# A change to a kernel

A Trainium2 kernel in Tile for eight cores. Each change is traced through the code before it is run; then its result is given, and at the end why.

## The inputs

From the reference program:

~~~python
kernel_name = 'mk_conv_preact_d2_conv_nhwc512_r2_5e03ec'
_drawn_inputs = setup_float32
def setup_float32(seed: int=0):
    np.random.seed(seed)
    _w = jnp.asarray
    def _rec_inputs():
        import jax
        import jax.numpy as jnp
        _gk = jax.random.key(0)
        x = -0.0003929 + 0.9999 * jax.random.normal(jax.random.fold_in(_gk, 1), (8, 32, 32, 256), jnp.float32)
        return x
    x = _rec_inputs()
    def _L0_conv_setup():
        import jax, jax.numpy as jnp
        import numpy as np
        DIM = 256
        NUM_HEADS = 8
        B, NW, W = (8, 32, 32)
        key = jax.random.key(0)
        k1, k2, k3 = jax.random.split(key, 3)
        x = jax.random.normal(k1, (B, NW, W, DIM), dtype=jnp.float32)
        w_qkv = jax.random.normal(k2, (DIM, 3 * DIM), dtype=jnp.float32) * DIM ** (-0.5)
        w_proj = jax.random.normal(k3, (DIM, DIM), dtype=jnp.float32) * DIM ** (-0.5)
        b_proj = jnp.zeros((DIM,), dtype=jnp.float32)
        return {'x': x, 'w_qkv': w_qkv, 'w_proj': w_proj, 'b_proj': b_proj}
    _L0_conv_all = _L0_conv_setup()
    _L0_conv_in = {k: v for k, v in _L0_conv_all.items() if k in ('w_qkv', 'w_proj', 'b_proj')}
    del _L0_conv_all
    def _L1_conv_setup():
        import jax, jax.numpy as jnp
        import numpy as np
        key = jax.random.key(0)
        k1, k2, k3, k4, k5 = jax.random.split(key, 5)
        B, H, W, C = (4, 32, 32, 256)
        ratio = 8
        d = C // ratio
        x = jax.random.normal(k1, (B, H, W, C), dtype=jnp.float32)
        Wq = jax.random.normal(k2, (C, d), dtype=jnp.float32) * np.sqrt(2.0 / C)
        Wk = jax.random.normal(k3, (C, d), dtype=jnp.float32) * np.sqrt(2.0 / C)
        Wv = jax.random.normal(k4, (C, C), dtype=jnp.float32) * np.sqrt(2.0 / C)
        gamma = jax.random.normal(k5, (1,), dtype=jnp.float32)
        return {'x': x, 'Wq': Wq, 'Wk': Wk, 'Wv': Wv, 'gamma': gamma}
    _L1_conv_all = _L1_conv_setup()
    _L1_conv_in = {k: v for k, v in _L1_conv_all.items() if k in ('Wq', 'Wk', 'Wv', 'gamma')}
    del _L1_conv_all
    return {'x': x, 'L0_conv_w_qkv': _L0_conv_in['w_qkv'], 'L0_conv_w_proj': _L0_conv_in['w_proj'], 'L0_conv_b_proj': _L0_conv_in['b_proj'], 'L1_conv_Wq': _L1_conv_in['Wq'], 'L1_conv_Wk': _L1_conv_in['Wk'], 'L1_conv_Wv': _L1_conv_in['Wv'], 'L1_conv_gamma': _L1_conv_in['gamma']}
def setup_float32(seed=0):
    import zlib
    import numpy as np
    out = dict(_drawn_inputs(seed))
    spreads = {'L0_conv_b_proj': (0.0, 0.1)}
    factors = {}
    for name, (base, spread) in spreads.items():
        noise = np.random.default_rng([zlib.crc32(name.encode()), seed]).standard_normal(out[name].shape)
        drawn = base * np.exp(spread * noise) if base else spread * noise
        out[name] = jnp.asarray(drawn.astype(out[name].dtype))
    for name, factor in factors.items():
        out[name] = (out[name] * factor).astype(out[name].dtype)
    return out
def setup_inputs():
    return {k: jnp.asarray(v).astype(jnp.bfloat16) for k, v in setup_float32(0).items()}
~~~

## The kernel

This version passes the check below.

~~~python
import ml_dtypes
import numpy as np
from concourse import mybir
import concourse.bass as bass
from concourse.libnrt import PhysicalAddress, get_dma_mask_from_physical, logical_to_physical_core_id
BF = mybir.dt.bfloat16
F32 = mybir.dt.float32
U32 = mybir.dt.uint32
ALU = mybir.AluOpType
ACTF = mybir.ActivationFunctionType
AX = mybir.AxisListType
ENG = mybir.EngineType
ALLCORES = ("core_a", "core_b", "hbm")
def input_shard_spec():
    return {"x": (ALLCORES, None, None, None)}
def _consts():
    eye = np.eye(128, dtype=np.float32)
    blk32 = np.kron(np.eye(4), np.ones((32, 32))).astype(np.float32)
    eyex = np.repeat(np.tile(np.eye(32, dtype=np.float32), (4, 1)), 16, axis=1)
    cb = np.concatenate([eye, blk32, eyex], axis=1).astype(ml_dtypes.bfloat16)
    grp = np.kron(np.eye(16), np.ones((8, 8))).astype(np.float32) / (8 * 1024.0)
    e2 = np.zeros((128, 1), np.float32)
    e2[32] = e2[96] = 1.0
    mask = np.kron(np.eye(4), np.ones((32, 1))).astype(np.float32)
    cf = np.concatenate([grp, e2, mask], axis=1).astype(np.float32)
    return cb, cf
def kernel(tc, ins, outs):
    nc = tc.nc
    x, out = ins["x"], outs[0]
    T, C, H = 8, 256, 4
    SCALE = 32 ** -0.5
    xv = x.rearrange("b h w c -> (b h w) c").rearrange("(t p) c -> p t c", p=128)
    ov = out.rearrange("b h w c -> b (h w) c").rearrange("b (t p) c -> p b t c", p=128)
    cb, cf = _consts()
    cb_d = nc.inline_tensor(cb, name="const_bf")
    cf_d = nc.inline_tensor(cf, name="const_f32")
    with tc.sbuf_pool(name="sb", bufs=1) as sb, tc.sbuf_pool(name="wk", bufs=3) as wk, \
            tc.manual_schedule(engines={ENG.PE}):
        x_sb = sb.tile([128, T, C], BF, name="x_sb")
        wqkv = sb.tile([128, 2, 768], BF, name="wqkv")
        wpr = sb.tile([128, 8, 256], BF, name="wpr")
        wq1 = sb.tile([128, 2, 2, 64], BF, name="wq1")
        wk1 = sb.tile([128, 2, 2, 64], BF, name="wk1")
        wv1 = sb.tile([128, 2, 256], BF, name="wv1")
        cbt = sb.tile([128, 768], BF, name="cbt")
        cft = sb.tile([128, 133], F32, name="cft")
        b_bc = sb.tile([128, 256], BF, name="b_bc")
        gam = sb.tile([128, 1], BF, name="gam")
        gamf = sb.tile([128, 1], F32, name="gamf")
        ident, bones, eyex = cbt[:, 0:128], cbt[:, 128:256], cbt[:, 256:768]
        hones = cbt[:, 128:256].rearrange("p (h k) -> p h k", k=32)[:, :, 0]
        grpm, e2c, hmask = cft[:, 0:128], cft[:, 128:129], cft[:, 129:133]
        warm = sb.tile([128, 512], BF, name="warm")
        ones1 = sb.tile([128, 1], BF, name="ones1")
        vbd = [sb.tile([128, 16, 128, 2], BF, name=f"vbd{i}") for i in range(2)]
        kbd = [sb.tile([128, 32, 4, 32], BF, name=f"kbd{i}") for i in range(2)]
        v1 = sb.tile([128, T, 257], BF, name="v1")
        x1 = sb.tile([128, T, 2, 129], BF, name="x1")
        xb = sb.tile([128, T, C], F32, name="xb")
        nc.sync.dma_start(out=x_sb[:, 0:4], in_=xv[:, 0:4])
        nc.scalar.dma_start(out=x_sb[:, 4:8], in_=xv[:, 4:8])
        nc.sync.dma_start(out=cbt[:, 0:128], in_=cb_d[:, 0:128])
        nc.scalar.dma_start(out=cft[:], in_=cf_d[:, :])
        nc.sync.dma_start(out=wqkv[:], in_=ins["L0_conv_w_qkv"].rearrange("(k p) d -> p k d", p=128))
        nc.scalar.preload_act_table_set("natural_log_exp_and_others")
        nc.vector.memset(warm[:].bitcast(U32), 0)
        nc.vector.memset(ones1[:], 1.0)
        nc.gpsimd.memset(wq1[:].bitcast(U32), 0)
        nc.gpsimd.memset(wk1[:].bitcast(U32), 0)
        for i in range(2):
            nc.gpsimd.memset(vbd[i][:].bitcast(U32), 0)
        nc.gpsimd.memset(v1[:, :, 256:257], 1.0)
        nc.gpsimd.memset(x1[:, :, :, 128:129], 1.0)
        nc.sync.dma_start(out=cbt[:, 128:768], in_=cb_d[:, 128:768])
        nc.sync.dma_start(out=b_bc[:], in_=ins["L0_conv_b_proj"][:].unsqueeze(0).broadcast_to([128, 256]))
        for h in range(H):
            nc.sync.dma_start(out=wpr[32 * h:32 * h + 32], in_=ins["L0_conv_w_proj"].rearrange("(q d) c -> d q c", d=32))
        nc.sync.dma_start(out=wv1[:], in_=ins["L1_conv_Wv"].rearrange("(k p) d -> p k d", p=128))
        for r in range(2):
            nc.sync.dma_start(out=wq1[:, :, r, 0:32], in_=ins["L1_conv_Wq"].rearrange("(k p) d -> p k d", p=128))
            nc.sync.dma_start(out=wk1[:, :, r, 0:32], in_=ins["L1_conv_Wk"].rearrange("(k p) d -> p k d", p=128))
        nc.sync.dma_start(out=gam[:], in_=ins["L1_conv_gamma"][:].unsqueeze(0).broadcast_to([128, 1]))
        for t in (0, 1, 2, 3, 4, 5):
            nc.gpsimd.tensor_tensor(out=xb[:, t], in0=x_sb[:, t], in1=b_bc[:], op=ALU.add)
        nc.gpsimd.tensor_copy(gamf[:], gam[:])
        def heat(wps, n):
            for i in range(n):
                nc.tensor.matmul(wps[:], lhsT=warm[:, 0:128], rhs=warm[:], start=True, stop=True)
        def gn_stats(g, pool, tag, fill):
            st = sb.tile([128, 4], F32, name=f"st{tag}")
            nc.vector.tensor_scalar(out=st[:, 0:2], in0=g[:, :, 128], scalar1=-1.0, scalar2=None, op0=ALU.mult)
            for ck in range(2):
                junk = wk.tile([128, 128], BF, name="junk")
                nc.vector.scalar_tensor_tensor(out=junk[:], in0=g[:, ck, 0:128], scalar=1.0, in1=ident, op0=ALU.mult,
                                               op1=ALU.mult, accum_out=st[:, 2 + ck:3 + ck])
            fill(0)
            pg = pool.tile([128, 4], F32, name="pg", tag="pa" if tag == "a" else "ps")
            nc.tensor.matmul(pg[:], lhsT=grpm, rhs=st[:], start=True, stop=True)
            fill(1)
            nm = sb.tile([128, 2], F32, name=f"nm{tag}")
            nc.vector.tensor_copy(nm[:], pg[:, 0:2])
            m2 = sb.tile([128, 2], F32, name=f"m2{tag}")
            nc.vector.tensor_tensor(out=m2[:], in0=nm[:], in1=nm[:], op=ALU.mult)
            var = sb.tile([128, 2], F32, name=f"var{tag}")
            nc.vector.scalar_tensor_tensor(out=var[:], in0=pg[:, 2:4], scalar=1e-5, in1=m2[:], op0=ALU.add, op1=ALU.subtract)
            lnv = sb.tile([128, 2], F32, name=f"lnv{tag}")
            nc.scalar.activation(out=lnv[:], in_=var[:], func=ACTF.Ln)
            rstd = sb.tile([128, 2], F32, name=f"rstd{tag}")
            nc.scalar.activation(out=rstd[:], in_=lnv[:], func=ACTF.Exp, scale=-0.5)
            nb = sb.tile([128, 1], F32, name=f"nb{tag}")
            nc.scalar.activation(out=nb[:], in_=nm[:, 1:2], func=ACTF.Copy, scale=rstd[:, 1:2])
            return rstd, nm, nb
        def norm_evac(hT, psT, stats):
            rstd, nm, nb = stats
            for ck, hf, e in ((0, 0, "v"), (1, 0, "a"), (0, 1, "v"), (1, 1, "v")):
                sl = slice(hf * 512, hf * 512 + 512)
                if e == "v":
                    nc.vector.tensor_scalar(out=hT[:, ck, sl], in0=psT[ck][hf][:], scalar1=nm[:, ck:ck + 1],
                                            scalar2=rstd[:, ck:ck + 1], op0=ALU.add, op1=ALU.mult)
                else:
                    nc.scalar.activation(out=hT[:, ck, sl], in_=psT[ck][hf][:], func=ACTF.Identity, scale=rstd[:, ck:ck + 1], bias=nb[:])
        hT = sb.tile([128, 2, 1024], BF, name="hT")
        kT = sb.tile([128, 2, 1024], BF, name="kT")
        vT = [sb.tile([128, 16, 32, 2], BF, name=f"vT{i}") for i in range(2)]
        vX = [sb.tile([128, 16, 32, 2], BF, name=f"vX{i}") for i in range(2)]
        qT = sb.tile([128, 2, 1024], BF, name="qT")
        oT = [sb.tile([128, 8, 2, 16, 4], BF, name=f"oT{i}") for i in range(2)]
        h1T = sb.tile([128, 2, 1024], BF, name="h1T")
        q_aug = sb.tile([128, 1024], BF, name="q_aug")
        kS = sb.tile([128, 1024], BF, name="kS")
        with tc.psum_pool(name="psA", bufs=4, reuse_waits="tile") as ps:
            wps = ps.tile([128, 512], F32, name="wps", tag="pa")
            heat(wps, 6)
            g0 = ps.tile([128, 2, 129], F32, name="g0", tag="pa")
            xps = [[ps.tile([128, 512], BF, name=f"xT{ck}{hf}", tag="ps") for hf in range(2)] for ck in range(2)]
            for t in range(T):
                for ck in range(2):
                    blk = x_sb[:, t, ck * 128:ck * 128 + 128]
                    nc.tensor.matmul(g0[:, ck, 0:128], lhsT=blk, rhs=blk, start=(t == 0 and ck == 0), stop=(t == T - 1), skip_group_check=True)
                    nc.tensor.matmul(g0[:, ck, 128:129], lhsT=blk, rhs=ones1[:], start=False, stop=(t == T - 1), skip_group_check=True)
            def fill0(k):
                for t in range(T):
                    nc.tensor.transpose(xps[k][t // 4][:, t % 4 * 128:t % 4 * 128 + 128], x_sb[:, t, k * 128:k * 128 + 128], ident)
                if k:
                    heat(wps, 5)
            norm_evac(hT, xps, gn_stats(g0, ps, "a", fill0))
            def proj(base, hg, hf):
                p = ps.tile([128, 512], F32, name="pq", tag="pa")
                for ck in range(2):
                    nc.tensor.matmul(p[:], lhsT=wqkv[:, ck, base + hg * 128:base + hg * 128 + 128],
                                     rhs=hT[:, ck, hf * 512:hf * 512 + 512], start=(ck == 0), stop=(ck == 1))
                return p
            def evac(o, i, e):
                if e == "a":
                    nc.scalar.copy(out=o, in_=i)
                else:
                    nc.vector.tensor_copy(o, i)
            def v_unit(hg, hf, e):
                p = proj(512, hg, hf)
                evac(vT[hg][:, hf * 8:hf * 8 + 8].rearrange("p w k v -> p w v k"),
                     p[:].rearrange("p (w v k) -> p w v k", v=2, k=32), e)
            def v_block(hg):
                nc.vector.transpose(out=vX[hg][:].rearrange("p w k v -> p (w k v)").bitcast(F32),
                                    in_=vT[hg][:].rearrange("p w k v -> p (w k v)").bitcast(F32))
                for h in range(H):
                    (nc.sync, nc.gpsimd)[h % 2].dma_start(out=vbd[hg][32 * h:32 * h + 32, :, 32 * h:32 * h + 32, :], in_=vX[hg][32 * h:32 * h + 32])
            def k_unit(hg, hf, e):
                evac(kT[:, hg, hf * 512:hf * 512 + 512], proj(256, hg, hf)[:], e)
            def q_unit(hg, hf, e):
                evac(qT[:, hg, hf * 512:hf * 512 + 512], proj(0, hg, hf)[:], e)
            def k_mask(hg, w0, nw, hs=range(H)):
                kk = kT[:, hg, w0 * 32:(w0 + nw) * 32].rearrange("p (w k) -> p w k", k=32)
                for h in hs:
                    nc.vector.tensor_scalar(out=kbd[hg][:, w0:w0 + nw, h], in0=kk, scalar1=hmask[:, h:h + 1], scalar2=None, op0=ALU.mult)
            B = [dict() for _ in range(4)]
            def S(b):
                hg, w0 = b // 2, (b % 2) * 16
                s = B[b]["s"] = ps.tile([128, 32, 16], F32, name="s", tag="ps")
                for g in range(16):
                    w = w0 + g
                    nc.tensor.matmul(s[:, :, g], lhsT=kbd[hg][:, w].rearrange("p h k -> p (h k)"), rhs=qT[:, hg, w * 32:w * 32 + 32],
                                     start=(g == 0), stop=False, skip_group_check=True)
            def MX(b):
                m = B[b]["m"] = wk.tile([128, 16], BF, name="m")
                nc.vector.tensor_reduce(out=m[:], in_=B[b]["s"][:].rearrange("p q g -> p g q"), axis=AX.X, op=ALU.max, apply_transpose=True, negate=True)
            def DD(b):
                D = B[b]["D"] = wk.tile([128, 32, 16], BF, name="D")
                nc.vector.tensor_tensor(out=D[:], in0=eyex.rearrange("p (q g) -> p q g", g=16),
                                        in1=B[b]["m"][:].unsqueeze(1).broadcast_to([128, 32, 16]), op=ALU.mult)
            def DM(b):
                nc.tensor.matmul(B[b]["s"][:].rearrange("p a b -> p (a b)"), lhsT=bones, rhs=B[b]["D"][:].rearrange("p a b -> p (a b)"),
                                 start=False, stop=True, skip_group_check=True)
            def EX(b):
                PT = B[b]["PT"] = wk.tile([128, 512], BF, name="PT")
                nc.scalar.activation(out=PT[:], in_=B[b]["s"][:].rearrange("p a b -> p (a b)"), func=ACTF.Exp, scale=SCALE)
            def RS(b):
                s2 = B[b]["s"][:].rearrange("p a b -> p (a b)")
                for c in range(4):
                    nc.tensor.matmul(s2[:, 4 * c:4 * c + 4], lhsT=B[b]["PT"][:, 128 * c:128 * c + 128], rhs=hones, start=True, stop=True)
            def RI(b):
                ri = B[b]["rc"] = wk.tile([128, 16], BF, name="rc")
                with nc.allow_low_precision("softmax denominators"):
                    nc.vector.reciprocal(ri[:], B[b]["s"][:].rearrange("p a b -> p (a b)")[:, 0:16])
            def PO(b):
                B[b]["o"] = ps.tile([128, 512], F32, name="o", tag="ps")
            def RB(b, n=0):
                r = B[b]["r"] = ps.tile([128, 512], F32, name="r", tag="pa" if b < 2 else "ps")
                heat(r, n)
                for c in range(4):
                    for h in range(H):
                        nc.tensor.matmul(r[32 * h:32 * h + 32, 128 * c:128 * c + 128],
                                         lhsT=B[b]["rc"][:, 4 * c + h:4 * c + h + 1].broadcast_to([128, 32]), rhs=ident, start=True, stop=True)
            def CP(b):
                rinv = B[b]["ri"] = wk.tile([128, 512], BF, name="rinv")
                nc.scalar.copy(out=rinv[:], in_=B[b]["r"][:])
            def LN(b):
                r = B[b]["r"] = ps.tile([128, 512], F32, name="r", tag="ps")
                nc.tensor.matmul(r[:], lhsT=bones, rhs=B[b]["PT"][:], start=True, stop=True)
                lnr = wk.tile([128, 512], F32, name="lnr")
                nc.scalar.activation(out=lnr[:], in_=r[:], func=ACTF.Ln)
                rinv = B[b]["ri"] = wk.tile([128, 512], F32, name="rinvf")
                nc.scalar.activation(out=rinv[:], in_=lnr[:], func=ACTF.Exp, scale=-1.0)
            def PV(b):
                hg, w0 = b // 2, (b % 2) * 16
                o = B[b]["o"]
                o3 = o[:].rearrange("p (q g) -> p q g", g=16)
                p3 = B[b]["PT"][:].rearrange("p (q g) -> p q g", g=16)
                for g in range(16):
                    w = w0 + g
                    nc.tensor.matmul(o3[:, :, g], lhsT=vbd[hg][:, w // 2, :, w % 2], rhs=p3[:, :, g], start=True, stop=True)
            def OE(b):
                hg, hf = b // 2, b % 2
                nc.vector.tensor_tensor(out=oT[hg][:, :, hf].rearrange("p ql g qh -> p qh ql g"),
                                        in0=B[b]["o"][:].rearrange("p (qh ql g) -> p qh ql g", ql=8, g=16),
                                        in1=B[b]["ri"][:].rearrange("p (qh ql g) -> p qh ql g", ql=8, g=16), op=ALU.mult)
            PP = {}
            def PR(hg):
                pp = PP[hg] = [None] * H
                for h in (2, 3, 0, 1):
                    pp[h] = ps.tile([128, 256], F32, name="pp", tag=("pa", "ps")[hg])
                for h in range(2, H if hg else 2):
                    nc.tensor.matmul(PP[hg][h][:], lhsT=ident, rhs=x_sb[:, 4 * hg + h, :], start=True, stop=False, skip_group_check=True)
                    nc.tensor.matmul(PP[hg][h][:], lhsT=ident, rhs=b_bc[:], start=False, stop=False, skip_group_check=True)
            def PJ(hg):
                for q in range(8):
                    for h in range(H):
                        pr = slice(32 * h, 32 * h + 32)
                        nc.tensor.matmul(PP[hg][h][:], lhsT=oT[hg][pr, q].rearrange("p f g qh -> p (f g qh)"), rhs=wpr[pr, q, :],
                                         start=(q == 0 and (h < 2 or hg == 0)), stop=(q == 7), skip_group_check=True)
            def XE(hg):
                for h in (0, 2, 1, 3):
                    t = 4 * hg + h
                    dst = x1[:, t, :, 0:128]
                    src = PP[hg][h][:].rearrange("p (k c) -> p k c", k=2)
                    if h >= 2 and hg:
                        nc.scalar.copy(out=dst, in_=src)
                    else:
                        nc.vector.tensor_tensor(out=dst, in0=src, in1=xb[:, t].rearrange("p (k c) -> p k c", k=2), op=ALU.add)
            G1 = {}
            def GN2(hg):
                if hg == 0:
                    G1["g"] = ps.tile([128, 2, 129], F32, name="g1", tag="pa")
                for t in (4 * hg, 4 * hg + 2, 4 * hg + 1, 4 * hg + 3):
                    for ck in range(2):
                        nc.tensor.matmul(G1["g"][:, ck, :], lhsT=x1[:, t, ck, 0:128], rhs=x1[:, t, ck, :], start=(t == 0 and ck == 0),
                                         stop=(t == T - 1), skip_group_check=True)
            with tc.manual_schedule(engines={ENG.DVE, ENG.Activation}):
                k_unit(0, 0, "a")
                q_unit(0, 0, "a")
                k_mask(0, 0, 16)
                k_unit(0, 1, "a")
                v_unit(0, 0, "a")
                S(0)
                k_mask(0, 16, 16, (0, 1))
                MX(0)
                v_unit(0, 1, "a")
                q_unit(0, 1, "a")
                k_mask(0, 16, 16, (2,))
                DD(0)
                k_mask(0, 16, 16, (3,))
                k_unit(1, 0, "a")
                DM(0)
                EX(0)
                v_block(0)
                S(1)
                MX(1)
                v_unit(1, 0, "a")
                k_mask(1, 0, 16, (0,))
                v_unit(1, 1, "a")
                DD(1)
                k_mask(1, 0, 16, (1,))
                v_block(1)
                q_unit(1, 0, "a")
                k_mask(1, 0, 16, (2, 3))
                k_unit(1, 1, "a")
                RS(0)
                DM(1)
                EX(1)
                RI(0)
                q_unit(1, 1, "a")
                S(2)
                k_mask(1, 16, 16)
                RB(0)
                MX(2)
                CP(0)
                RS(1)
                RI(1)
                S(3)
                DD(2)
                PO(0)
                PV(0)
                MX(3)
                DM(2)
                EX(2)
                RB(1)
                CP(1)
                PO(1)
                PV(1)
                DD(3)
                DM(3)
                EX(3)
                OE(0)
                LN(2)
                PO(2)
                PV(2)
                OE(1)
                RS(3)
                RI(3)
                PO(3)
                PV(3)
                RB(3)
                CP(3)
                PR(0)
                OE(2)
                PJ(0)
                PR(1)
                OE(3)
                XE(0)
                PJ(1)
                GN2(0)
                XE(1)
                GN2(1)
            x1ps = [[ps.tile([128, 512], BF, name=f"x1T{ck}{hf}", tag=("ps", "pa")[hf]) for hf in range(2)] for ck in range(2)]
            wp1 = ps.tile([128, 512], F32, name="wp1", tag="pa")
            def fill1(k):
                for t in range(T):
                    nc.tensor.transpose(x1ps[k][t // 4][:, t % 4 * 128:t % 4 * 128 + 128], x1[:, t, k, 0:128], ident)
                if k:
                    heat(wp1, 6)
            norm_evac(h1T, x1ps, gn_stats(G1["g"], ps, "b", fill1))
        SCH = [(128 * i, 128) for i in range(8)]
        NS = len(SCH)
        mine = [sb.tile([128, n // 128, C], BF, name=f"mine{c}") for c, (i0, n) in enumerate(SCH)]
        every = [sb.tile([128, 8, n // 128, C], BF, name=f"every{c}") for c, (i0, n) in enumerate(SCH)]
        with tc.psum_pool(name="psS", bufs=2, reuse_waits="tile") as psS, tc.psum_pool(name="psB", bufs=2, reuse_waits="tile") as psB:
            negm = sb.tile([128, 8], BF, name="negm")
            pm = sb.tile([128, 2], F32, name="pm")
            PT1 = [wk.tile([128, 8, 128], BF, name="PT1") for c in range(8)]
            def KQ(w1, dst, c0, c1, q, parts, tag="st"):
                p = psB.tile([128, 512], F32, name="pk", tag=tag)
                for ck in range(2):
                    nc.tensor.matmul(p[:, 0:c1 - c0], lhsT=w1[:, ck].rearrange("p r c -> p (r c)"), rhs=h1T[:, ck, c0:c1], start=(ck == 0), stop=(ck == 1))
                n = (c1 - c0) // len(parts)
                for i, e in enumerate(parts):
                    o, src = dst[:, c0 + i * n:c0 + i * n + n], p[:, i * n:i * n + n]
                    if q and e == "a":
                        nc.scalar.activation(out=o, in_=src, func=ACTF.Identity, bias=e2c)
                    elif q:
                        nc.vector.tensor_scalar(out=o, in0=src, scalar1=e2c, scalar2=None, op0=ALU.add)
                    else:
                        evac(o, src, e)
            VP = {}
            def VM(i, ts):
                if i not in VP:
                    VP[i] = psS.tile([128, 4, 256], F32, name="s1")
                for t in ts:
                    for ck in range(2):
                        nc.tensor.matmul(VP[i][:, t, :], lhsT=h1T[:, ck, (4 * i + t) * 128:(4 * i + t) * 128 + 128], rhs=wv1[:, ck, :],
                                         start=(ck == 0), stop=(ck == 1))
            def VE(i, t0, n, e):
                dst, src = v1[:, 4 * i + t0:4 * i + t0 + n, 0:256], VP[i][:, t0:t0 + n]
                if e == "a":
                    nc.scalar.activation(out=dst, in_=src, func=ACTF.Copy, scale=gamf[:])
                else:
                    nc.vector.tensor_scalar(out=dst, in0=src, scalar1=gamf[:], scalar2=None, op0=ALU.mult)
            SS = {}
            def S1(it):
                s = SS[it] = psS.tile([128, 1024], F32, name="s1")
                for hf in range(2):
                    pr = slice(64 * hf, 64 * hf + 64)
                    nc.tensor.matmul(s[:, hf * 512:hf * 512 + 512], lhsT=kS[pr, it * 128:it * 128 + 128],
                                     rhs=q_aug[pr, hf * 512:hf * 512 + 512], start=True, stop=True)
            def M1(it):
                nc.vector.tensor_reduce(out=negm[:, it:it + 1], in_=SS[it][:], axis=AX.X, op=ALU.max, negate=True)
            def S0(hf):
                s = psB.tile([128, 512], F32, name="s0", tag="b")
                if hf == 0:
                    SS[0] = s
                pr = slice(64 * hf, 64 * hf + 64)
                nc.tensor.matmul(s[:], lhsT=kS[pr, 0:128], rhs=q_aug[pr, hf * 512:hf * 512 + 512], start=True, stop=True)
                nc.vector.tensor_reduce(out=pm[:, hf:hf + 1], in_=s[:], axis=AX.X, op=ALU.max, negate=True)
                if hf:
                    nc.vector.tensor_tensor(out=negm[:, 0:1], in0=pm[:, 0:1], in1=pm[:, 1:2], op=ALU.min)
            def MR(it):
                sl = slice(it * 128, it * 128 + 128)
                mr = SS[it][:, 0:128]
                nc.tensor.matmul(mr, lhsT=negm[:, it:it + 1].broadcast_to([128, 128]), rhs=ident, start=True, stop=True)
                for r in range(2):
                    nc.scalar.copy(out=kS[64 * r + 32:64 * r + 33, sl], in_=mr[64 * r + 32:64 * r + 33, :])
            def ST(it):
                st = [psB.tile([128, 4, 128], F32, name="st", tag="st") for r in range(2)]
                for i in range(4):
                    for r in range(2):
                        jt = 4 * r + i
                        pr = slice(64 * r, 64 * r + 64)
                        nc.tensor.matmul(st[r][:, i, :], lhsT=q_aug[pr, jt * 128:jt * 128 + 128], rhs=kS[pr, it * 128:it * 128 + 128],
                                         start=True, stop=True)
                for r in range(2):
                    nc.scalar.activation(out=PT1[it][:, 4 * r:4 * r + 4, :], in_=st[r][:], func=ACTF.Exp)
            PO = {}
            def PV1(it):
                po = PO[it] = psB.tile([128, 257], F32, name="po", tag="b")
                for jt in range(T):
                    nc.tensor.matmul(po[:], lhsT=PT1[it][:, jt, :], rhs=v1[:, jt, :], start=(jt == 0), stop=(jt == T - 1))
            def Y(it):
                po = PO[it]
                ri = wk.tile([128, 1], F32, name="ri")
                nc.vector.reciprocal(ri[:], po[:, 256:257])
                nc.vector.scalar_tensor_tensor(out=mine[it][:, 0].rearrange("p (k c) -> p k c", k=2),
                                               in0=po[:, 0:256].rearrange("p (k c) -> p k c", k=2), scalar=ri[:],
                                               in1=x1[:, it, :, 0:128], op0=ALU.mult, op1=ALU.add)
            with tc.manual_schedule(engines={ENG.DVE, ENG.Activation}):
                KQ(wq1, q_aug, 0, 512, True, "a")
                KQ(wk1, kS, 0, 256, False, "v", "b")
                KQ(wq1, q_aug, 512, 1024, True, "a")
                VM(0, (0,))
                S0(0)
                VM(0, (1, 2))
                S0(1)
                VM(0, (3,))
                VE(0, 0, 4, "a")
                VM(1, (0, 1, 2, 3))
                MR(0)
                KQ(wk1, kS, 256, 512, False, "a", "b")
                VE(1, 0, 4, "v")
                S1(1)
                ST(0)
                M1(1)
                S1(2)
                KQ(wk1, kS, 512, 1024, False, "a", "b")
                PV1(0)
                MR(1)
                M1(2)
                ST(1)
                S1(3)
                M1(3)
            for it in range(8):
                if it < 6:
                    MR(it + 2)
                if it:
                    PV1(it)
                if it < 6:
                    ST(it + 2)
                if it < 4:
                    S1(it + 4)
                    M1(it + 4)
                Y(it)
        with tc.collective(replica_groups=[list(range(8))], shared_outs=[e[:] for e in every], sems=NS) as cc:
            for arm in tc.SwitchCoreId([ENG.Pool, ENG.SP], n=512):
                rank = arm.logical % 8
                if rank == 0:
                    cc.wait_entry_barrier(synchronizes=[])
                    for c, (i0, n) in enumerate(SCH):
                        t0, nt = i0 // 128, n // 128
                        nc.sync.dma_start(out=ov[:, 0, t0:t0 + nt], in_=mine[c][:])
                        cc.wait_inc(cc.sems[c], 3 * 16 + 4 * 8, acquire=[every[c][:]])
                        for i in range(nt):
                            nc.sync.dma_start(out=ov[:, 1:8, t0 + i], in_=every[c][:, 1:8, i])
                    continue
                dst = logical_to_physical_core_id(arm.logical - rank, arm.node_id_4, trn_type="TRN2")
                pa = PhysicalAddress.from_phys(dst, node_id=arm.node_id_4)
                mask = get_dma_mask_from_physical(arm.pa.phys, dst)
                for c in range(NS):
                    cc.remote_dma(every[c][:, rank], mine[c][:], remote_sem=cc.sems[c], pid=pa.pnc,
                                  routing_id=pa.rid, dma_engine_mask=mask)
~~~

## The check

Each version is built for the chip and then run in the instruction-level simulator with its race detector on. The run must end, and the outputs must be finite and agree with the reference within bounds. A version can fail by a data race, a semaphore race, a deadlock, NaN or inf, wrong values, a read of memory that it has not written, or a refusal by the build. The simulator fills memory that was never written with NaN and refuses most reads of bytes that still belong to an earlier tile. Tile gives a tile its slot at its first write; tiles of one tag take their slots in the order in which the code first writes them, while other ready work may be reordered; a deadlock over slots is found when the kernel is built.

## Change 1, to the kernel above

~~~diff
--- before.py
+++ after.py
@@ -370,22 +370,25 @@
                     else:
                         evac(o, src, e)
             VP = {}
-            def VM(i, ts):
-                if i not in VP:
-                    VP[i] = psS.tile([128, 4, 256], F32, name="s1")
+            def VM(ts, pool=None, tag=None):
+                if pool is not None:
+                    p = pool.tile([128, len(ts) if tag else 4, 256], F32, name="pv" if tag else "s1", tag=tag or "s1")
+                    for i, t in enumerate(ts):
+                        VP[t] = (p, i)
                 for t in ts:
                     for ck in range(2):
-                        nc.tensor.matmul(VP[i][:, t, :], lhsT=h1T[:, ck, (4 * i + t) * 128:(4 * i + t) * 128 + 128], rhs=wv1[:, ck, :],
+                        nc.tensor.matmul(VP[t][0][:, VP[t][1], :], lhsT=h1T[:, ck, t * 128:t * 128 + 128], rhs=wv1[:, ck, :],
                                          start=(ck == 0), stop=(ck == 1))
-            def VE(i, t0, n, e):
-                dst, src = v1[:, 4 * i + t0:4 * i + t0 + n, 0:256], VP[i][:, t0:t0 + n]
+            def VE(t, n, e):
+                p, i = VP[t]
+                dst, src = v1[:, t:t + n, 0:256], p[:, i:i + n]
                 if e == "a":
                     nc.scalar.activation(out=dst, in_=src, func=ACTF.Copy, scale=gamf[:])
                 else:
                     nc.vector.tensor_scalar(out=dst, in0=src, scalar1=gamf[:], scalar2=None, op0=ALU.mult)
             SS = {}
             def S1(it):
-                s = SS[it] = psS.tile([128, 1024], F32, name="s1")
+                s = SS[it] = psS.tile([128, 1024], F32, name="s1", tag="s1")
                 for hf in range(2):
                     pr = slice(64 * hf, 64 * hf + 64)
                     nc.tensor.matmul(s[:, hf * 512:hf * 512 + 512], lhsT=kS[pr, it * 128:it * 128 + 128],
@@ -433,37 +436,45 @@
                 KQ(wq1, q_aug, 0, 512, True, "a")
                 KQ(wk1, kS, 0, 256, False, "v", "b")
                 KQ(wq1, q_aug, 512, 1024, True, "a")
-                VM(0, (0,))
+                KQ(wk1, kS, 256, 512, False, "v", "b")
                 S0(0)
-                VM(0, (1, 2))
+                VM((0, 1), psB, "st")
                 S0(1)
-                VM(0, (3,))
-                VE(0, 0, 4, "a")
-                VM(1, (0, 1, 2, 3))
+                VE(0, 2, "a")
+                VM((2, 3, 6, 7), psS)
+                VE(2, 2, "v")
                 MR(0)
-                KQ(wk1, kS, 256, 512, False, "a", "b")
-                VE(1, 0, 4, "v")
                 S1(1)
+                M1(1)
                 ST(0)
-                M1(1)
+                VE(6, 2, "a")
+                VM((4, 5), psB, "b")
+                VE(4, 2, "v")
+                MR(1)
                 S1(2)
-                KQ(wk1, kS, 512, 1024, False, "a", "b")
-                PV1(0)
-                MR(1)
                 M1(2)
                 ST(1)
+                PV1(0)
+                MR(2)
                 S1(3)
                 M1(3)
-            for it in range(8):
+                PV1(1)
+                ST(2)
+                MR(3)
+                KQ(wk1, kS, 512, 1024, False, "a", "b")
+                S1(4)
+                M1(4)
+                Y(0)
+                Y(1)
+            for it in range(2, 8):
+                PV1(it)
+                if it < 7:
+                    ST(it + 1)
                 if it < 6:
                     MR(it + 2)
-                if it:
-                    PV1(it)
-                if it < 6:
-                    ST(it + 2)
-                if it < 4:
-                    S1(it + 4)
-                    M1(it + 4)
+                if it < 5:
+                    S1(it + 3)
+                    M1(it + 3)
                 Y(it)
         with tc.collective(replica_groups=[list(range(8))], shared_outs=[e[:] for e in every], sems=NS) as cc:
             for arm in tc.SwitchCoreId([ENG.Pool, ENG.SP], n=512):
~~~

### Trace

1. The diff, in order:
   - `VM` now takes `(ts, pool, tag)`. It allocates `pv` of shape [128, len(ts), 256] F32 under a psB tag, or `s1` of shape [128, 4, 256] in psS, and `VP[t]` holds `(tile, index)`.
   - `VE(t, n, e)` reads `VP[t]` and writes `v1[:, t:t+n, 0:256]`.
   - `S1` names its tag `"s1"` explicitly.
   - The manual block is reordered. `KQ(wk1, kS, 256, 512)` moves up to DVE, and the v projection is split over psB `st`, psS `s1` and psB `b`.
   - `PV1(0)`, `PV1(1)`, `ST(2)`, `MR(2)` and `MR(3)` go ahead of `KQ(wk1, kS, 512, 1024, False, "a", "b")`. Then come `S1(4)`, `M1(4)`, `Y(0)`, `Y(1)`.
   - The tail loop runs `it` = 2..7 in the order PV1, ST(it+1), MR(it+2), S1(it+3), M1(it+3), Y.

2. PSUM space. An `s1` tile is 1024 F32 = 4096 bytes, which is 2 banks; 2 bufs give 4 banks. psB has tags `st` and `b`, each with bufs=2 and at most 512 F32 = 2048 bytes per tile, which is 2 + 2 banks. `pv` is 2*256*4 = 2048 bytes, one bank. The total is 8 banks, as the Trainium skill's PSUM page gives per partition. Space fits.

3. `VM`/`VE` indices. `VM((0, 1), psB, "st")` gives `VP[0]=(p,0)` and `VP[1]=(p,1)`; `VE(0, 2, "a")` reads `p[:, 0:2]`. `VM((2, 3, 6, 7), psS)` gives indices 0..3; `VE(2, 2, "v")` reads 0:2 and `VE(6, 2, "a")` reads 2:4. `VM((4, 5), psB, "b")` gives 0 and 1, read by `VE(4, 2, "v")`. All eight t of `v1` are written before `PV1(0)`, with column 256 from the early memset. The indices are right.

4. Could `start=True` on the second half of a `pv` bank spoil the first half? The first `t` has finished both `ck` matmuls before the second `t` starts, since PE is in program order. The PSUM page says the flag clears bits and leaves data. Nothing later accumulates into the first half, so its sum stands.

5. Reads of `kS`. `MR(1)`, `MR(2)` and `MR(3)` write row 32 and row 96 at columns 128:512. Those columns are filled by `KQ(wk1, kS, 0, 256, ...)` and `KQ(wk1, kS, 256, 512, False, "v", "b")`, both earlier. `S1(3)` reads 384:512, also filled. `S1(4)` reads 512:640, filled only by the last `KQ`, which stands directly before it.

6. Slots of `st`, in write order: q KQ 0:512, q KQ 512:1024, `pv`(0,1), the pair of ST(0), the pair of ST(1), the pair of ST(2). `pv`(0,1) needs the first KQ's evacuation on ACT, which is earlier. ST(0) needs the second KQ's evacuation and `VE(0, 2, "a")`, both earlier on ACT. Each later pair needs the `Exp` of the previous pair, which is earlier in code. No loop there.

7. Slots of `s1`: VM(2,3,6,7), S1(1), S1(2), S1(3), S1(4). S1(2) reuses the VM tile, whose readers `VE(2, ...)` and `VE(6, ...)` precede it. S1(3) needs S1(1)'s readers `M1(1)` and `MR(1)`, both earlier. S1(4) needs `M1(2)` and `MR(2)`, both earlier. This tag closes too.

8. Slots of `b`, in write order: k KQ 0:256, k KQ 256:512, S0(0), S0(1), `pv`(4,5), PO[0], PO[1], then the KQ of 512:1024, then PO[2].
   - S0(0) and S0(1) take over the two KQ slots after the DVE evacuations, which come earlier.
   - S0(0)'s tile is `SS[0]`, last read by `MR(0)`; S0(1) is last read by its reduce. Both come before VM((4, 5)).
   - `pv`(4,5) takes one of those slots and PO[0] the other.
   - PO[1] reuses the slot of `pv`(4,5), free after `VE(4, 2, "v")`, which is earlier on DVE.
   - The next entry is `p = psB.tile([128, 512], F32, name="pk", tag=tag)` with `tag="b"`. Both slots now hold PO[0] and PO[1].

9. Who frees PO[0] or PO[1]? Their only readers are in `Y`: `nc.vector.reciprocal(ri[:], po[:, 256:257])` and the `scalar_tensor_tensor` on `po[:, 0:256]`. `Y(0)` and `Y(1)` are coded after `M1(4)`. So the KQ matmul must wait for `Y(0)` or `Y(1)` to finish on DVE.

10. Can `Y(0)` run before `M1(4)`? Both calls sit at the indentation inside `with tc.manual_schedule(engines={ENG.DVE, ENG.Activation}):`, so DVE keeps the written order: `M1(4)`, then `Y(0)`, then `Y(1)`. `M1(4)` reads `SS[4][:]`, written by `S1(4)` on PE. PE is under the outer `tc.manual_schedule(engines={ENG.PE})`, so `S1(4)` is behind the matmuls of the KQ. Independently of queue order, `S1(4)` also reads `kS[pr, 512:640]`, which ahead of it only that KQ's ACT copy writes.

11. The cycle is therefore: KQ 512:1024 matmul (PE) waits for a `b` slot; the slot waits for `Y(0)` or `Y(1)` (DVE); these are queued behind `M1(4)`; `M1(4)` waits for `S1(4)`; `S1(4)` waits for the KQ. No other `b` slot exists with `bufs=2`. The earlier code had no such loop, since this KQ was written before `PV1(0)`, while only the S0 tiles held the tag.

12. The remaining tail: with `it`=2, PV1(2) needs a slot from `Y(0)`, ST(3), MR(4), S1(5), M1(5) and Y(2) follow. At `it`=6, ST(7) runs and both `MR` and `S1` are skipped; `MR(7)` came at `it`=5 and `S1(7)` at `it`=4. Every chunk gets its `Y`, so `mine[c]` would be complete. Nothing else fails here.

13. Weighing. Shapes, banks and data order hold. The one fault is the `b` tag loop of step 11, which holds on every schedule because PE and DVE are both in written order there. A slot deadlock is met while the kernel is built, before any value is computed. The forecast is a deadlock.

Verdict before the run: it deadlocks (chance of passing: 3 in 100).

### Result

The version deadlocked.

~~~text
concourse.bass_interp.DeadlockException: Deadlock detected!
Tile pk_896 (needed by I-897, InstMatmult from kernel.py::362) is waiting for a slot of tag 'b' of pool 'psB' (bufs=2); all of that tag's slots are held by po_856, po_872.
If the tiles on a line above must be live at the same time, raise bufs= for their tag or give some of them another tag.
Core 0, ins I-898, InstMatmult from kernel.py::362 deadlocked waiting for instruction I-897, InstMatmult from kernel.py::362 to start in instruction I-898
Core 0, ins I-899, InstTensorCopy from kernel.py::155 deadlocked waiting for instruction I-898, InstMatmult from kernel.py::362 to complete in instruction I-899
Core 0, ins I-901, InstMatmult from kernel.py::394 deadlocked waiting for instruction I-899, InstTensorCopy from kernel.py::155 to complete in instruction I-901
Core 0, ins I-901, InstMatmult from kernel.py::394 deadlocked waiting for instruction I-898, InstMatmult from kernel.py::362 to start in instruction I-901
Core 0, ins I-902, InstMatmult from kernel.py::394 deadlocked waiting for instruction I-899, InstTensorCopy from kernel.py::155 to complete in instruction I-902
Core 0, ins I-902, InstMatmult from kernel.py::394 deadlocked waiting for instruction I-901, InstMatmult from kernel.py::394 to start in instruction I-902
Core 0, ins I-903, InstTensorReduce from kernel.py::397 deadlocked waiting for instruction I-901, InstMatmult from kernel.py::394 to complete in instruction I-903
Core 0, ins I-903, InstTensorReduce from kernel.py::397 deadlocked waiting for instruction I-902, InstMatmult from kernel.py::394 to complete in instruction I-903
Core 0, ins I-905, InstReciprocal from kernel.py::431 deadlocked waiting for instruction I-903, InstTensorReduce from kernel.py::397 to start in instruction I-905
Core 0, ins I-906, InstTensorScalarPtr from kernel.py::432 deadlocked waiting for instruction I-905, InstReciproc
~~~

## Trying a fix

Steps 9 to 11 found this fault. In the message, pk_896 is the 512:1024 KQ tile, po_856 and po_872 are PO[0] and PO[1], I-903 is M1(4), and I-905 opens Y(0). Y(0) has to precede this KQ; the rest of the order can stay.

~~~diff
--- before.py
+++ after.py
@@ -462,8 +462,8 @@
                 ST(2)
                 MR(3)
+                Y(0)
                 KQ(wk1, kS, 512, 1024, False, "a", "b")
                 S1(4)
                 M1(4)
-                Y(0)
                 Y(1)
             for it in range(2, 8):
~~~

Y(0) needs only PV1(0) and x1, and now stands before M1(4) on DVE, so PO[0] frees a b slot for KQ. PO[2] can follow KQ's ACT copy or Y(1). No tile or bank is added. In the tail, the st and s1 slots and the three PT1 slots find earlier readers. A fault hidden behind the deadlock is the remaining risk, and looks small. Chance of passing: 93 in 100.

The patched version passed the check.

The pass confirms that Y(0) ahead of the KQ cures the deadlock, and that the check met no second fault; the patched version was not run on a chip. It gives up M1(4) going ahead of Y(0) on DVE. "Y(0) has to precede this KQ" is too strong: Y(1) there instead, or tag "st" for this KQ, would also break the cycle by the code, though neither was run.

## Why change 1 failed

The rule comes from the message and the code: a tile waits until its tag has a free slot, so the last reader of at least one holder must not stand, in a fixed engine order, behind work that needs the waiting tile. In the starting kernel the `KQ` of 512:1024 stood before `PV1(0)`, when no `PO` tile held a slot of tag `b`.

On a chip. The build stops while the instructions are being ordered, so no program exists and nothing reaches a chip.

The trace in hindsight. The forecast was right, for the cause that the message prints. Steps 8 to 11 decided it.

Step 11 is false in "while only the S0 tiles held the tag": in the starting kernel the `KQ` of 256:512 had already taken a `b` slot after the two S0 tiles, so the tag's two latest tiles in write order were S0(1) and that `pk`.

Step 12 is false in "PV1(2) needs a slot from `Y(0)`": the `KQ` of 512:1024 comes before PO[2] in the tag and needs the first slot freed, so PO[2] takes one freed by the other `Y` or by the copy of that `KQ`.

The failing version stopped before its tail loop could run. The patched version has the same tail loop and passed with it, which bears out the rest of step 12.

To carry over. When a short-lived tile's first write is moved behind others of its tag in a manually ordered block, list the tag's holders at that point and check that every read and write of at least one, and all that these wait for, can run without the moved tile: none of it may need that tile or stand, on a fixed-order engine, behind work that does.
